# A change to a kernel

A Trainium2 kernel in Tile. Each change is traced through the code before it is run; then its result is given, and at the end why.

## The inputs

From the reference program:

~~~python
kernel_name = 'mk_conv_attn_hybrid_d2_conv_nchw256_68f6f3'
~~~

The reference program's inputs, by name, type and shape:

~~~text
x: float32 [2, 256, 64, 64]
L0_conv_W_in: float32 [256, 512]
L0_conv_conv_w: float32 [256, 4]
L0_conv_conv_b: float32 [256]
L0_conv_W_x: float32 [256, 48]
L0_conv_W_dt: float32 [16, 256]
L0_conv_b_dt: float32 [256]
L0_conv_A_log: float32 [256, 16]
L0_conv_D: float32 [256]
L0_conv_W_out: float32 [256, 256]
L1_attn_ln_gamma: float32 [256]
L1_attn_ln_beta: float32 [256]
L1_attn_f_in_proj_w: float32 [1024, 256]
L1_attn_f_conv_w: float32 [512, 1, 4]
L1_attn_f_conv_b: float32 [512]
L1_attn_f_x_proj_w: float32 [48, 512]
L1_attn_f_dt_proj_w: float32 [512, 16]
L1_attn_f_dt_proj_b: float32 [512]
L1_attn_f_A_log: float32 [512, 16]
L1_attn_f_D: float32 [512]
L1_attn_f_out_proj_w: float32 [256, 512]
L1_attn_b_in_proj_w: float32 [1024, 256]
L1_attn_b_conv_w: float32 [512, 1, 4]
L1_attn_b_conv_b: float32 [512]
L1_attn_b_x_proj_w: float32 [48, 512]
L1_attn_b_dt_proj_w: float32 [512, 16]
L1_attn_b_dt_proj_b: float32 [512]
L1_attn_b_A_log: float32 [512, 16]
L1_attn_b_D: float32 [512]
L1_attn_b_out_proj_w: float32 [256, 512]
L1_ffn_Wr: float32 [256, 8]
L1_ffn_br: float32 [8]
L1_ffn_W1: float32 [8, 256, 256]
L1_ffn_b1: float32 [8, 256]
L1_ffn_g1: float32 [8, 256]
L1_ffn_be1: float32 [8, 256]
L1_ffn_m1: float32 [8, 256]
L1_ffn_v1: float32 [8, 256]
L1_ffn_W2: float32 [8, 256, 256]
L1_ffn_b2: float32 [8, 256]
L1_ffn_g2: float32 [8, 256]
L1_ffn_be2: float32 [8, 256]
L1_ffn_m2: float32 [8, 256]
L1_ffn_v2: float32 [8, 256]
L1_ffn_Wo: float32 [8, 256, 256]
L1_ffn_bo: float32 [8, 256]
~~~

## The kernel

This version passes the check below. Parts that the changes do not touch are left out, as marked.

~~~python
from contextlib import ExitStack
import concourse.bass as bass
import concourse.tile as tile
from concourse import mybir
from concourse.masks import make_identity
from concourse._compat import with_exitstack
F32 = mybir.dt.float32
AF = mybir.ActivationFunctionType
ALU = mybir.AluOpType
AX = mybir.AxisListType
P = 128
NB, C, L = 2, 256, 4096
KC = C // P
T = 512
NCH = L // T
NS = 16
DTR = 16
XC = 64
QN = 8
SG = 4
CG = P // SG
POOL_C = (0, 2, 5)
POOL_HALF = (4, 0)
SUMS = {(0, 0): (-1,), (2, 0): (0, 1), (4, 0): (2, 3), (6, 0): (4,), (7, 0): (5, 6)}
POOL_AT = {0: "b3", 1: "c0 b4", 2: "b5", 3: "c2 b6", 4: "b7", 5: "h4 b8", 6: "c5 b9", 7: "b10"}
HUGE = 1e37
TILES = [(r, col, (col - r) % 2) for r, col in ((0, 0), (1, 1), (0, 1), (1, 0))]
SLOTS = {
    2: dict(xs=(-23, -22), conv=(-20,), dbc=-16, dt=(-14, -13), z=(-10, -9), out=(7, 8)),
    4: dict(
        xs=(-31, -30, -24, -23), conv=(-26, -21), dbc=-17, dt=(-15, -13, -11, -9), z=(-6, -5, -3, -2),
# ... lines 32 to 37 stand in the diff
ACT_ROOM, ACT_BEHIND = 2.6, 1.2
V_CW, V_CB, V_DB, V_D, V_A = 0, 4, 5, 6, 7
NV = V_A + NS
M_B, M_G, M_BE, M_M, M_V = range(5)
class Scan:
    def __init__(self, params, din, batch, layer, flip):
        self.params, self.din, self.nj = params, din, din // P
        self.batch, self.layer, self.flip = batch, layer, flip
    def cols(self, c):
        c = NCH - 1 - c if self.flip else c
        return slice(c * T, (c + 1) * T)
class Slots:
    QUEUES = ("sp", "pe", "act", "dve0", "dve", "pool", "pe2")
    def __init__(self):
        self.at = {}
        self.products, self.acts, self.banks = {}, {}, []
    def count(self, slot, products=0, acts=0, banks=()):
        self.products[slot] = self.products.get(slot, 0) + products
        self.acts[slot + 1] = self.acts.get(slot + 1, 0) + acts
        self.banks.extend((slot, slot + n, 1) for n in banks)
    def put(self, slot, queue, fn):
        self.at.setdefault((slot, queue), []).append(fn)
# ... lines 60 to 63 left out
        for slot in range(first, end):
# ... lines 65 to 67 left out
def hybrid_kernel(ctx: ExitStack, tc: tile.TileContext, a: dict, out: bass.AP):
    nc = tc.nc
    PSUM = bass.MemoryType.PSUM
    DRAM = bass.MemoryType.DRAM
    const = ctx.enter_context(tc.tile_pool(name="const", bufs=1))
    drp = ctx.enter_context(tc.tile_pool(name="drp", bufs=1, space=DRAM))
    ident = const.tile([P, P], F32, name="ident")
    make_identity(nc, ident)
    columns = const.tile([P, 6], F32, name="columns")
    one_col, eps3, eps5, eps10, huge, mean_col = (columns[:, k : k + 1] for k in range(6))
    for column, value in (
        (one_col, 1.0), (eps3, 1e-3), (eps5, 1e-5), (eps10, 1e-10), (huge, HUGE), (mean_col, 1.0 / C),
# ... lines 80 to 95 left out
    t_dram = [drp.tile([P, KC, L], F32, name=f"t_dram{b}") for b in range(NB)]
    n2_dram = [drp.tile([P, NCH, KC, T], F32, name=f"n2_dram{b}") for b in range(NB)]
    nf_dram = [drp.tile([P, NCH, KC, T], F32, name=f"nf_dram{b}") for b in range(NB)]
    sc = const.tile([P, 2, E, KC], F32, name="sc")
    of = const.tile([P, 2, E, KC], F32, name="of")
    wr = const.tile([P, KC, E], F32, name="wr")
    br = const.tile([P, E], F32, name="br")
    early, u_dram, featured = {}, {}, set()
    def rsqrt(dst, src, eps, scale=1.0):
        nc.scalar.activation(dst, src, AF.Ln, bias=eps, scale=scale)
        nc.scalar.activation(dst, dst, AF.Exp, scale=-0.5)
    def over_channels(t):
        return t.rearrange("p (o t) -> p o t", o=1).to_broadcast([P, KC, T])
    with ExitStack() as st:
        wp = st.enter_context(tc.tile_pool(name="wp", bufs=1))
        wk = st.enter_context(tc.tile_pool(name="wk", bufs=1))
        bcp = st.enter_context(tc.tile_pool(name="bcp", bufs=4))
        bcd = st.enter_context(tc.tile_pool(name="bcd", bufs=2, space=DRAM))
        bqp = st.enter_context(tc.tile_pool(name="bqp", bufs=6))
        ps_y = st.enter_context(tc.tile_pool(name="ps_y", bufs=1, space=PSUM))
        ps_d = st.enter_context(tc.tile_pool(name="ps_d", bufs=2, space=PSUM))
        psp = st.enter_context(tc.tile_pool(name="psp", bufs=3, space=PSUM))
        lngb = const.tile([P, 2, KC], F32, name="lngb")
        nc.sync.dma_start(lngb, a["ln_gb"])
        one_row = const.tile([P, 1], F32, name="one_row")
        nc.sync.dma_start(one_row, a["one_row"])
        stack = const.tile([P, CG], F32, name="stack")
        nc.vector.tensor_reduce(
            stack, ident.rearrange("p (c s) -> p c s", s=SG), AX.X, ALU.add
        )
# ... lines 126 to 151 stand in the diff
                w["out"] = wp.tile([P, nj, C], F32, tag="w_out", name=f"w_out_{tag}")
                nc.sync.dma_start(w["out"], job.params["W_out"].rearrange("(j p) n -> p j n", p=P))
            def small():
# ... lines 155 to 160 stand in the diff
                    nc.scalar.mul(
                        w["conv"][:, j, k, :], half, w["vec"][:, j, V_CW + k : V_CW + k + 1]
                    )
            def diagonal(j):
                if j == 0:
                    job.diagonal = wp.tile([P, nj, P], F32, tag="w_d", name=f"w_d_{tag}")
                nc.scalar.mul(
                    job.diagonal[:, j, :].rearrange("p (q c) -> p q c", q=SG),
                    ident.rearrange("p (c q) -> p q c", q=SG), w["vec"][:, j, V_D : V_D + 1],
                )
# ... lines 171 to 188 stand in the diff
            return st6
        def group_norm(st6, jobs_of, tag):
            mv = wk.tile([P, KC, 2], F32, tag="mv", name=f"mv_{tag}")
            for k in range(KC):
                nc.vector.bn_aggr(mv[:, k, :], st6[:, k, :, :].rearrange("p c s -> p (c s)"))
            mean, var = mv[:, :, 0], mv[:, :, 1]
            g16 = wk.tile([P, T], F32, tag="th", name=f"g16_{tag}", bufs=3)
            g16, blk8 = g16[:, : P // 8], g16[:, P : 2 * P]
            nc.vector.tensor_reduce(g16, ident.rearrange("p (g k) -> p g k", k=8), AX.X, ALU.add)
            nc.vector.tensor_scalar(
                blk8.rearrange("p (g k) -> p g k", k=8),
                g16.rearrange("p (g o) -> p g o", o=1).to_broadcast([P, P // 8, 8]),
                1.0 / 8, None, ALU.mult,
            )
            ps = psp.tile([P, T], F32, tag="ps", name=f"gm_{tag}")
            nc.tensor.matmul(ps[:, :KC], blk8, mean, start=True, stop=True)
            dm = wk.tile([P, KC], F32, tag="dm", name=f"dm_{tag}")
            nc.vector.tensor_tensor(dm, mean, ps[:, :KC], ALU.subtract)
            nc.vector.tensor_tensor(dm, dm, dm, ALU.mult)
            nc.vector.tensor_tensor(dm, dm, var, ALU.add)
            nc.tensor.matmul(ps[:, KC : 2 * KC], blk8, dm, start=True, stop=True)
            gs = wp.tile([P, KC], F32, tag="gn_s", name=f"gn_s_{tag}", bufs=2)
            rsqrt(gs, ps[:, KC : 2 * KC], eps5)
            gb = wp.tile([P, KC], F32, tag="gn_b", name=f"gn_b_{tag}", bufs=2)
            nc.vector.scalar_tensor_tensor(gb, ps[:, :KC], -1.0, gs, ALU.mult, ALU.mult)
            jobs_of.gs, jobs_of.gb = gs, gb
        l0 = dict(W_in=a["l0_W_in"], W_x=a["l0_W_x"], W_dt=a["l0_W_dt"], W_out=a["l0_W_out"], vec=a["l0_vec"], bias=a["l0_bias"])
        lf, lb = (
            {k: a[f"{d}_{k}"] for k in ("W_in", "W_x", "W_dt", "W_out", "vec", "bias")} for d in "fb"
        )
        kinds = [(l0, 256, 0, False), (lf, 512, 1, False), (lb, 512, 1, True)]
        jobs = [Scan(p, d, b, layer, flip) for b in range(NB) for p, d, layer, flip in kinds]
        steps = [(job, c) for job in jobs for c in range(NCH)]
        starts = [sum(8 * job.nj for job, _ in steps[:i]) for i in range(len(steps) + 1)]
        cks = [{} for _ in steps]
        tags = [f"{n}_{c}" for n in range(len(jobs)) for c in range(NCH)]
        def norm(i):
# ... lines 226 to 231 stand in the diff
                def load():
                    alloc()
                    nc.sync.dma_start(ck["nx"], n2_dram[b][:, NCH - 1 - c, :, :])
                sl.put(s0 - 44, "sp", load)
                return
            def load_x():
                ck["x"] = wk.tile([P, KC, T], F32, tag="x", name=f"x_{tag}")
                src = t_dram[b] if job.layer else a["x"][b].rearrange("(k p) l -> p k l", p=P)
                nc.sync.dma_start(ck["x"], src[:, :, s])
            if job.layer == 0:
                def scale():
                    alloc()
                    for k in range(KC):
                        nc.scalar.activation(
                            ck["nx"][:, k, :], ck["x"][:, k, :], AF.Identity,
                            bias=job.gb[:, k : k + 1], scale=job.gs[:, k : k + 1],
                        )
                sl.put(s0 - 32, "sp", load_x)
                sl.put(s0 - 25, "act", scale)
                return
            def mean():
                ck["ps"] = psp.tile([P, T], F32, tag="ps", name=f"mean_{tag}")
# ... lines 254 to 257 left out
            def centre():
                ck["cen"] = wk.tile([P, KC, T], F32, tag="cen", name=f"cen_{tag}")
                nc.vector.tensor_tensor(ck["cen"], ck["x"], over_channels(ck["ps"]), ALU.subtract)
            def square():
                alloc()
                nc.scalar.activation(ck["nx"], ck["cen"], AF.Square)
            def variance():
                ck["var"] = psp.tile([P, T], F32, tag="ps", name=f"var_{tag}")
                for k in range(KC):
                    nc.tensor.matmul(
                        ck["var"], mean_w, ck["nx"][:, k, :], start=(k == 0), stop=(k == KC - 1)
                    )
            def roots():
                ck["r1"] = psp.tile([P, T], F32, tag="ps", name=f"r1_{tag}")
                rsqrt(ck["r1"], ck["var"], eps5)
                rsqrt(ck["var"], ck["var"], eps10, scale=1.0 + 1e-5)
            def divide():
                nc.vector.tensor_tensor(ck["nx"], ck["cen"], over_channels(ck["r1"]), ALU.mult)
                nc.vector.tensor_tensor(ck["cen"], ck["cen"], over_channels(ck["var"]), ALU.mult)
            def add():
                nc.gpsimd.tensor_tensor(ck["x"], ck["x"], ck["nx"], ALU.add)
            def affine():
                for k in range(KC):
                    nc.scalar.activation(
                        ck["nx"][:, k, :], ck["cen"][:, k, :], AF.Identity,
                        bias=lngb[:, 1, k : k + 1], scale=lngb[:, 0, k : k + 1],
                    )
# ... lines 285 to 293 stand in the diff
            s0 += 6 if c == 0 else 0
            sl.count(s0 - 44, 2, 0, (1,))
            sl.count(s0 - 43, 0, 1)
            sl.count(s0 - 41, 2, 4, (2,))
            sl.count(s0 - 40, 0, 0, (1,))
            sl.count(s0 - (36 if c else 39), 0, 2.3)
        def in_proj(job, ck, half, j, name):
            ps = psp.tile([P, T], F32, tag="ps", name=name)
# ... lines 302 to 314 stand in the diff
                    ps[0] = in_proj(job, ck, 0, j, f"xs_{tag}_{j}")
                def act():
                    pair = slice(j // 2 * 2, j // 2 * 2 + 2)
                    if j % 2 == 0:
                        ck["xs", j // 2] = wk.tile([P, 2, T + 3], F32, tag="xs", name=f"xs_{tag}_{j}")
                        nc.scalar.copy(ck["xs", j // 2][:, :, 0:3], job.kept[:, pair, :])
                    nc.scalar.copy(ck["xs", j // 2][:, j % 2, 3:], ps[0])
                    if j % 2:
                        nc.scalar.copy(job.kept[:, pair, :], ck["xs", j // 2][:, :, T:])
                return (0, "pe", pe), (1, "act", act)
            def conv(jp):
                v, th = {}, {}
                def pe():
                    for r in range(2):
                        v[r] = psp.tile([P, T], F32, tag="ps", name=f"conv_{tag}_{jp}{r}")
                    for k in range(5):
# ... lines 331 to 337 stand in the diff
                def act(r):
                    j = 2 * jp + r
                    th[r] = wk.tile([P, T], F32, tag="th", name=f"thx_{tag}_{j}", bufs=3)
# ... lines 341 to 349 stand in the diff
                    (2, "dve0", lambda: dve(0)), (3, "dve0", lambda: dve(1)),
                )
            def x_proj():
                v = {}
                def pe():
# ... lines 355 to 366 stand in the diff
                return (0, "pe", pe), (1, "act", act)
            def softplus(j):
                v = {}
# ... lines 370 to 376 stand in the diff
                    nc.scalar.activation(v["dt"], v["ps"], AF.Abs)
                    nc.scalar.activation(v["dt"], v["dt"], AF.Exp, scale=-1.0)
                    nc.scalar.activation(v["dt"], v["dt"], AF.Ln, bias=one_col)
                def dve():
                    nc.vector.scalar_tensor_tensor(v["dt"], v["ps"], 0.0, v["dt"], ALU.max, ALU.add)
                def pool():
# ... lines 383 to 390 stand in the diff
                    (0, "pe", pe), (1, "act", act), (2, "dve", dve), (2, "pool", pool),
                    (3, "sp", lambda: store("dt")), (4, "sp", lambda: store("xdt")),
                )
            def gate(j):
                v = {}
                def pe():
                    v["ps"] = in_proj(job, ck, 1, j, f"z_{tag}_{j}")
                def act():
# ... lines 399 to 407 stand in the diff
                for d, queue, fn in work:
# ... lines 409 to 415 stand in the diff
                put(at["dt"][j], softplus(j))
                sl.count(s0 + at["dt"][j], 1, 3, (2,))
                sl.count(s0 + at["z"][j], 2, 1, (2,))
            for jp in range(nj // 2):
                put(at["conv"][jp], conv(jp))
                sl.count(s0 + at["conv"][jp], 5, 1, (1, 2))
# ... lines 422 to 428 stand in the diff
        quads = [
            (i, jp, n) for i, (job, _) in enumerate(steps) for jp in range(job.nj // 2) for n in range(QN)
        ]
        nq = len(quads)
        bq, da, y = {}, {}, {}
        pending, wanted = [], []
        def at(g):
            i, jp, n = quads[g]
            return i, 2 * jp + n // SG, n % SG
        def load_states(i, h, sg):
            t = bcp.tile([P, T], F32, tag=f"bc{h}", name=f"bc{h}_{tags[i]}_{sg}", bufs=4)
            src = cks[i]["bc"][h, sg * SG : (sg + 1) * SG, :]
# ... lines 441 to 443 left out
            cks[i]["bc", h, sg] = t
        def load_rep(i, key, j):
            t = wk.tile([P, SG, T], F32, tag=f"r{key}", name=f"r{key}_{tags[i]}_{j}", bufs=2)
            src = cks[i]["rep", key, j].rearrange("(c o q) t -> c o (q t)", o=1, q=SG)
# ... lines 448 to 450 left out
            cks[i]["r" + key, j] = t
            if key == "dt":
# ... lines 453 to 457 left out
        def emit_cut(i, j):
            t, job = cks[i]["rdt", j], steps[i][0]
            a0 = cks[i]["a0", j] = wk.tile([P, 2, SG], F32, tag="a0", name=f"a0_{tags[i]}_{j}", bufs=2)
            for k in range(2):
                q = 2 * k + 1
                nc.scalar.activation(
                    a0[:, k, :], job.w["a"][:, j, q * SG : (q + 1) * SG], AF.Exp, scale=t[:, q, 0:1]
                )
            nc.scalar.activation(t[:, 1::2, 0], t[:, 1::2, 0], AF.Identity, scale=0.0, bias=huge)
        def load_later(i):
            for sg, (b, c) in enumerate(((-12, -6), (-10, -2), (-8, -2), (-6, 0))):
                pending.append((starts[i] + b, ("bc",), lambda sg=sg: load_states(i, 0, sg), i))
                pending.append((starts[i] + c, ("bc",), lambda sg=sg: load_states(i, 1, sg), i))
            for j in range(steps[i][0].nj):
                for key, off in (("xdt", (-10, -12)[j % 2]), ("dt", -9)):
                    pending.append(
                        (starts[i] + 8 * j + off, ("rep", key, j), lambda j=j, key=key: load_rep(i, key, j), i)
                    )
            pending.sort(key=lambda p: p[0])
# ... lines 477 to 481 left out
        def want_b(*gs):
            wanted.extend(g for g in gs if g < nq)
            while wanted:
                i, j, sg = at(wanted[0])
                if ("bc", 0, sg) not in cks[i] or ("rxdt", j) not in cks[i]:
# ... lines 487 to 490 left out
        def emit_b(g):
# ... lines 492 to 494 left out
            nc.gpsimd.tensor_tensor(bq[g], ck["rxdt", j], over_groups(ck["bc", 0, sg]), ALU.mult)
        def emit_decay(g, h):
# ... lines 497 to 500 left out
            da[g, h] = ps_d.tile([P, 2, T], F32, tag="da", name=f"da_{g}_{h}")
            for k in range(2):
                q = 2 * h + k
                nc.scalar.activation(
                    da[g, h][:, k, :], cks[i]["rdt", j][:, q, :], AF.Exp,
                    scale=steps[i][0].w["a"][:, j, q * SG + sg : q * SG + sg + 1],
                )
        def emit_join(g, h):
# ... lines 509 to 511 left out
            if c:
                nc.scalar.activation(
                    bq[g][:, q, 0:1], job.h[:, j, sg, q : q + 1], AF.Identity,
                    scale=cks[i]["a0", j][:, h, sg : sg + 1], bias=bq[g][:, q, 0:1],
# ... lines 516 to 519 left out
        def emit_scan(g, h):
# ... lines 521 to 524 left out
            nc.vector.tensor_tensor_scan(
                b if on_pool(g, h) else d, d, b,
                job.h[:, j, sg, 2 * h : 2 * h + 1] if c else 0.0, ALU.mult, ALU.add,
            )
        def emit_times_c(g, h):
            i, j, sg = at(g)
            d, two = da[g, h], slice(2 * h, 2 * h + 2)
            nc.vector.tensor_tensor(
                bq[g][:, two, :], d,
                cks[i]["bc", 1, sg].rearrange("p (o t) -> p o t", o=1).to_broadcast([P, 2, T]), ALU.mult,
            )
        def emit_carry(g, h):
            i, j, sg = at(g)
            d, two = da.pop((g, h)), slice(2 * h, 2 * h + 2)
            if not on_pool(g, h):
                nc.scalar.copy(steps[i][0].h[:, j, sg, two], d[:, :, T - 1])
        def emit_times_c_quad(g, groups=SG):
# ... lines 542 to 544 left out
            nc.gpsimd.tensor_tensor(
                b, b,
                cks[i]["bc", 1, sg].rearrange("p (o t) -> p o t", o=1).to_broadcast([P, groups, T]), ALU.mult,
# ... lines 548 to 555 left out
        def emit_skip(i, j):
            y[i, j] = ps_y.tile([P, T], F32, tag="y", name=f"y_{i}_{j}")
            nc.tensor.matmul(
                y[i, j], steps[i][0].diagonal[:, j, :], cks[i]["xc", j], start=True, stop=False
            )
        def emit_gate(i, j):
            sz = cks[i]["sz", j]
            nc.vector.scalar_tensor_tensor(sz, y.pop((i, j)), 0.5, sz, ALU.mult, ALU.mult)
# ... lines 564 to 574 left out
                v[m] = psp.tile([P, T], F32, tag="ps", name=f"o_{tag}_{m}")
# ... lines 576 to 593 left out
        def features(b, c, v, s0):
            featured.add((b, c))
            def mean():
                v["ps"] = psp.tile([P, T], F32, tag="ps", name=f"fmean_{b}{c}")
# ... lines 598 to 608 left out
            def variance():
# ... lines 610 to 614 left out
            def divide():
# ... lines 616 to 626 left out
        def scales():
            v, s0 = {}, starts[2]
            def load():
                v["bn"] = wk.tile([P, T], F32, tag="th", name="bn", bufs=3)
# ... lines 631 to 636 left out
            def shift():
                bn = v["bn"]
                nc.vector.tensor_tensor(sc, sc, bn[:, :, M_G], ALU.mult)
                nc.vector.tensor_tensor(of, bn[:, :, M_B], bn[:, :, M_M], ALU.subtract)
                nc.vector.tensor_tensor(of, of, sc, ALU.mult)
                nc.vector.tensor_tensor(of, of, bn[:, :, M_BE], ALU.add)
                nc.vector.tensor_scalar(wr, wr, 1.0 / NB, None, ALU.mult)
            sl.put(s0 - 17, "sp", load)
            sl.put(s0 - 12, "act", lambda: rsqrt(sc, v["bn"][:, :, M_V], eps3))
            sl.put(s0 - 11, "dve", shift)
        def experts():
            last = 2 * nq + 15
            banks = sorted(sl.banks, key=lambda r: r[0])
# ... lines 650 to 656 left out
            def sums_in(slot):
                n, h = divmod(slot % 16, 2)
                return 1.25 * len(SUMS.get((n, h), ())) + (1 if (n, h) in ((2, 0), (6, 0)) else 0)
# ... lines 660 to 662 left out
            def follows(l):
# ... lines 664 to 669 left out
                elif k:
# ... lines 671 to 673 left out
                if any(n >= len(times[w]) for w, n, _ in waits):
                    return None
                return max([todo[k][0] + 3] + [times[w][n] + d for w, n, d in waits])
            for slot in range(last):
                behind = max(0.0, behind) + sl.products.get(slot, 0) + sums_in(slot) - PE_ROOM
                act_behind = max(0.0, act_behind) + sl.acts.get(slot + 1, 0) - ACT_ROOM
                for l in (2, 1, 1, 0, 0):
                    at = follows(l)
                    if at is None or slot < at:
# ... lines 683 to 694 left out
        def emit_experts(put):
            ew, before = {}, {}
            def layer(x, dst, l, m, e, key):
                def pe():
                    ps = key["ps", l, m] = psp.tile([P, T], F32, tag="ps", name=f"e{l}{m}_{key['tag']}")
                    for k in range(KC):
                        nc.tensor.matmul(
                            ps, ew[l][:, k, m * P : (m + 1) * P], key[x][:, k, :],
                            start=(k == 0), stop=(k == KC - 1),
                        )
                def act():
                    if dst not in key:
                        key[dst] = wk.tile([P, KC, T], F32, tag=f"e{dst}", name=f"e{dst}_{key['tag']}")
                    if l == 2:
                        nc.scalar.copy(key[dst][:, m, :], key["ps", l, m])
                    else:
                        nc.scalar.activation(
                            key[dst][:, m, :], key["ps", l, m], AF.Relu,
                            bias=of[:, l, e, m : m + 1], scale=sc[:, l, e, m : m + 1],
                        )
                return pe, act
            def load_w(l, e, tag):
                ew[l] = wk.tile([P, KC, C], F32, tag=f"ew{l}", name=f"ew{l}_{tag}")
                nc.sync.dma_start(ew[l], a[("W1", "W2", "Wo")[l]][e].rearrange("(k p) n -> p k n", p=P))
            n = {}
            def load_n(b, c):
                n[b, c] = wk.tile([P, KC, T], F32, tag="en", name=f"en_{b}{c}")
                nc.sync.dma_start(n[b, c], nf_dram[b][:, c, :, :])
            def store(b, c, e, key, by):
                u = u_dram[b, c, e] = drp.tile([P, KC, T], F32, name=f"u_{b}{c}{e}")
                by.dma_start(u, key["u"])
            for b, c, e, times in put:
                key = {"tag": f"{b}{c}_{e}"}
                early[b, c] = e + 1
                if e == 0:
                    at = max(before.get(0, 0) + 3, min(r[0] for r in ready if r[1:] == (b, c)))
                    sl.put(at, "sp", lambda b=b, c=c: load_n(b, c))
                sl.put(times[0], "pe2", lambda b=b, c=c, key=key: key.update(n=n[b, c]))
                for l, (x, dst) in enumerate((("n", "h1"), ("h1", "h2"), ("h2", "u"))):
                    at = before.get(l, times[0] - 6) + 3
                    sl.put(at, "sp", lambda l=l, e=e, key=key: load_w(l, e, key["tag"]))
                    for m in range(KC):
                        slot = before[l] = times[l * KC + m]
                        pe, act = layer(x, dst, l, m, e, key)
# ... lines 739 to 741 left out
                queue = "pool" if times[-1] + 3 > 2 * nq - 8 else "sp"
                sl.put(times[-1] + 3, queue, lambda b=b, c=c, e=e, key=key, by=by: store(b, c, e, key, by))
        ready = []
        st6 = stats_of(0)
        for q in range(4):
# ... lines 747 to 749 left out
            )
            for k in range(KC):
                for h in range(2):
                    nc.vector.bn_stats(st6[:, k, 2 * q + h, :], t[:, k, h, :])
        group_norm(st6, jobs[0], "0")
        for i in range(len(steps)):
            norm(i)
            prepare(i)
            load_later(i)
            finish(i)
        scales()
        experts()
        st6 = stats_of(1)
# ... lines 763 to 769 stand in the diff
            def stat():
                for k in range(KC):
                    nc.vector.bn_stats(st6[:, k, n, :], v["x"][:, k, :])
# ... lines 773 to 780 stand in the diff
        emit_decay(0, 0)
        in_order()
        done = []
        for g in range(nq):
            i, jp, n = quads[g]
            for h in range(2):
                slot = 2 * g + h
                sl.run(slot, "sp")
                flush(slot)
                if (n, h) in ((2, 0), (6, 0)):
                    emit_skip(i, 2 * jp + n // SG)
                sl.run(slot, "pe")
                for m in SUMS.get((n, h), ()):
# ... lines 794 to 809 left out
                if h == 0:
                    for what in POOL_AT.get(n, "").split():
# ... lines 812 to 814 left out
                        elif what[0] == "h":
# ... lines 816 to 822 left out
        emit_gate(i, steps[i][0].nj - 1)
        sl.run_all(2 * nq, 2 * nq + 24)
        assert not sl.at
    with ExitStack() as st:
# ... lines 827 to 832 left out
        first = {(b, i): early.get((b, i), 0) for b in range(NB) for i in range(NCH)}
        rest, whole = [], []
        for i in range(NCH - 1, -1, -1):
            (whole if all(first[b, i] == E for b in range(NB)) else rest).append(i)
        rest.sort(key=lambda i: sum(first[b, i] for b in range(NB)))
        def load_n(i):
            if (0, i) in n:
                return
            for b in range(NB):
# ... lines 842 to 847 left out
        def layer_norm(i):
            for b in range(NB):
# ... lines 850 to 852 left out
                mean = psp.tile([P, T], F32, tag="ps", name=f"mean_m{i}{b}")
# ... lines 854 to 858 left out
                var = psp.tile([P, T], F32, tag="ps", name=f"var_m{i}{b}")
# ... lines 860 to 863 left out
                nc.vector.tensor_tensor(v, v, over_channels(r), ALU.mult)
        def both(i):
            n["sum", i] = mk.tile([P, KC, T], F32, tag="nm", name=f"nm_{i}", bufs=1)
            nc.gpsimd.tensor_tensor(n["sum", i], n[0, i], n[1, i], ALU.add)
        def logits(i):
            lt = psp.tile([P, q, E], F32, tag="ps", name=f"lt_{i}")
# ... lines 870 to 876 left out
            nc.vector.tensor_tensor(
                w, lt, br.rearrange("p (o e) -> p o e", o=1).to_broadcast([P, q, E]), ALU.add
# ... lines 879 to 886 left out
            nc.vector.tensor_reduce(sm, w, AX.X, ALU.add)
            nc.vector.reciprocal(sm, sm)
            nc.vector.tensor_tensor(w, w, over_experts(sm), ALU.mult)
        def spread(i):
            pt = psp.tile([P, T], F32, tag="ps", name=f"wt_{i}")
# ... lines 892 to 895 left out
            w_dram = drp.tile([E, T], F32, name=f"w_dram{i}")
# ... lines 897 to 903 left out
        def load_x(i):
            for b in range(NB):
                x[b, i] = mk.tile([P, KC, T], F32, tag="x", name=f"x_{i}{b}", bufs=6)
                nc.sync.dma_start(x[b, i], t_dram[b][:, :, i * T : (i + 1) * T])
        def bias(i):
            bi = mk.tile([P, KC, T], F32, tag="bi", name=f"bi_{i}", bufs=1)
            for m in range(KC):
                ps = psp.tile([P, T], F32, tag="ps", name=f"bi_{i}_{m}")
                nc.tensor.matmul(ps, bo[:, m * P : (m + 1) * P], wts[i], start=True, stop=True)
                nc.scalar.copy(bi[:, m, :], ps)
            for b in range(NB):
                nc.gpsimd.tensor_tensor(x[b, i], x[b, i], bi, ALU.add)
# ... lines 916 to 933 left out
        order = sorted(range(E), key=lambda e: e < first[NB - 1, rest[0]])
        def load_w(name, e):
            we[name, e] = mw.tile([P, KC, C], F32, name=f"{name}_{e}")
            nc.sync.dma_start(we[name, e], a[name][e].rearrange("(k p) n -> p k n", p=P))
        def layer(x, l, e, tag):
            h = mk.tile([P, KC, T], F32, tag=f"h{l}", name=f"h{l}_{tag}", bufs=2 + 2 * l)
            for m in range(KC):
                ps = psp.tile([P, T], F32, tag="ps", name=f"hp{l}_{tag}_{m}")
# ... lines 942 to 946 left out
                nc.scalar.activation(
                    h[:, m, :], ps, AF.Relu,
                    bias=of[:, l, e, m : m + 1], scale=sc[:, l, e, m : m + 1],
                )
            return h
        def weigh(b, i, e, h):
            nc.vector.tensor_tensor(h, h, over_channels(wb[i][:, e, :]), ALU.mult)
        def last_layer(b, i, e, h):
# ... lines 955 to 963 left out
            if ends:
                nc.vector.tensor_tensor(x[b, i], y[b, i], x[b, i], ALU.add)
                store(b, i)
        pairs = [
            (b, i, e) for i in rest
            for e in (order if i == rest[0] else range(E)) for b in range(NB) if e >= first[b, i]
        ]
        side = {i: [] for i in rest}
        for at, i in enumerate(rest):
# ... lines 973 to 977 left out
            ahead = []
            for j in whole[at : at + 1] + after:
                ahead += routes(j)
            every = max(1, len(now) // max(1, len(ahead)))
            while now or ahead:
                work += ahead[:1] + now[:every]
                ahead, now = ahead[1:], now[every:]
# ... lines 985 to 996 left out
        waiting = []
        done = {i: 0 for i in rest}
        count = {i: sum(p[1] == i for p in pairs) for i in rest}
        for at, (b, i, e) in enumerate(pairs):
# ... lines 1001 to 1003 left out
            h = layer(n[b, i], 0, e, f"{i}_{e}_{b}")
            h = layer(h, 1, e, f"{i}_{e}_{b}")
            if at == 0:
                logits(i)
            elif at == 1:
                spread(i)
            for p in {0: [], 1: [], 2: waiting[:1], 3: waiting[1:]}.get(at, waiting[-1:]):
# ... lines 1011 to 1024 left out
def kernel(**inputs):
# ... lines 1026 to 1029 left out
    def parts(v):
        v = v.reshape(-1, P, *v.shape[1:])
        return np.ascontiguousarray(np.swapaxes(v, 0, 1))
    def tiled(din):
        o = np.empty(din, np.int64)
        for jp in range(din // (2 * P)):
            for r, col, j in TILES:
                at, of = (2 * jp + r) * P + 64 * col, (2 * jp + j) * P + 64 * r
                o[at : at + 64] = np.arange(of, of + 64)
        return o
    def summed(din):
        return tiled(din).reshape(-1, CG, SG).swapaxes(1, 2).reshape(-1)
    def z_last(w):
        din = w.shape[1] // 2
        return np.concatenate([w[:, :din], w[:, din:][:, summed(din)]], axis=1)
    def vec(conv_w, conv_b, dt_b, D, A_log):
        o = tiled(len(D))
        conv_b, dt_b, D, A_log = conv_b[o], dt_b[o], D[o], A_log[summed(len(D))]
        cols = [conv_w.reshape(-1, 4), conv_b[:, None], dt_b[:, None], D[:, None]]
        nj = A_log.shape[0] // P
        decay = A_log.reshape(nj, SG, CG, NS // SG, SG).transpose(2, 4, 0, 1, 3).reshape(P, nj, NS)
        return np.concatenate([parts(np.concatenate(cols, axis=1)), decay], axis=2)
    def x_cols(w):
        w = w[tiled(w.shape[0])]
        o = np.zeros((w.shape[0], XC), w.dtype)
        o[:, :DTR] = w[:, :DTR]
        o[:, DTR + 1 : DTR + 1 + 2 * NS] = w[:, DTR:]
        return o
    def dt_rows(w, b):
        w, b = w[:, tiled(w.shape[1])], b[tiled(w.shape[1])]
        o = np.zeros((XC, w.shape[1]), w.dtype)
        o[:DTR] = w
        o[DTR] = b
        return o
    arrays = {"x": g["x"].reshape(NB, C, L)}
    def bias_row(b):
        o = np.zeros((P, len(b) // P, P // 2), b.dtype)
# ... lines 1067 to 1073 stand in the diff
    arrays["l0_W_x"] = x_cols(l0["W_x"])
    arrays["l0_W_dt"] = dt_rows(l0["W_dt"], l0["b_dt"])
    arrays["l0_bias"] = bias_row(l0["conv_b"])
    arrays["l0_vec"] = vec(l0["conv_w"], l0["conv_b"], l0["b_dt"], l0["D"], l0["A_log"])
    for d in "fb":
        l1 = {k[10:]: v for k, v in g.items() if k.startswith(f"L1_attn_{d}_")}
        arrays[f"{d}_W_in"] = z_last(l1["in_proj_w"].T)
        arrays[f"{d}_W_x"] = x_cols(l1["x_proj_w"].T)
        arrays[f"{d}_W_dt"] = dt_rows(l1["dt_proj_w"].T, l1["dt_proj_b"])
        arrays[f"{d}_W_out"] = l1["out_proj_w"].T[summed(l1["out_proj_w"].shape[1])]
        arrays[f"{d}_bias"] = bias_row(l1["conv_b"])
        arrays[f"{d}_vec"] = vec(l1["conv_w"], l1["conv_b"], l1["dt_proj_b"], l1["D"], l1["A_log"])
    arrays["ln_gb"] = np.stack(
# ... lines 1087 to 1089 left out
    for k in ("Wr", "W1", "W2", "Wo", "bo"):
        arrays[k] = ffn[k]
    arrays["br"] = ffn["br"].reshape(1, E)
    bn = np.stack([np.stack([ffn[f"{n}{l}"] for n in ("b", "g", "be", "m", "v")]) for l in (1, 2)])
    arrays["bn"] = bn.reshape(2, 5, E, KC, P).transpose(4, 0, 1, 2, 3)
    arrays = {f"in_{k}": np.ascontiguousarray(v) for k, v in arrays.items()}
    nc = bacc.Bacc("TRN2", target_bir_lowering=False, num_devices=1)
    aps = {
        k[3:]: nc.dram_tensor(k, v.shape, mybir.dt.from_np(v.dtype), kind="ExternalInput").ap()
        for k, v in arrays.items()
    }
    out = nc.dram_tensor("out_0", (NB, C, L), F32, kind="ExternalOutput").ap()
    with tile.TileContext(nc) as tc:
        hybrid_kernel(tc, aps, out)
    r = run_bass_kernel_spmd(nc, [arrays], core_ids=[0])
    return r.results[0]["out_0"].reshape(g["x"].shape)
~~~

## The check

Each version is built for the chip and then run in the instruction-level simulator with its race detector on. The run must end, and the outputs must be finite and agree with the reference within bounds. A version can fail by a data race, a semaphore race, a deadlock, NaN or inf, wrong values, a read of memory that it has not written, or a refusal by the build. The simulator fills memory that was never written with NaN and refuses most reads of bytes that still belong to an earlier tile. Tile gives a tile its slot at its first write; tiles of one tag take their slots in the order in which the code first writes them, while other ready work may be reordered; a deadlock over slots is found when the kernel is built.

## Change 1, to the kernel above

~~~diff
--- before.py
+++ after.py
@@ -32,6 +32,9 @@
         out=(16, 18),
     ),
 }
+AHEAD = 3
+AHEAD_SLOTS = dict(x=-7, scale=-5, xs=(-1, 0), conv=(2,), dbc=10, dt=(14, 22), z=(-4, 12))
+NARROW_W = {"w_in0": "ew0", "w_in1": "ew1", "w_conv": "eh2"}
 FIRST = -60
 E = 8
 PE_ROOM, PE_BEHIND = 3.8, 2.5
@@ -126,26 +129,37 @@
         half = const.tile([P, P // 2], F32, name="half")
         nc.vector.tensor_reduce(half, ident.rearrange("p (s c) -> p c s", s=2), AX.X, ALU.add)
         nc.vector.tensor_scalar(half, half, 0.5, None, ALU.mult)
+        dbc_rows = const.tile([P, T], F32, name="dbc_rows")
         sl = Slots()
         def load_weights(job, tag, s0):
             nj, w = job.nj, {}
             job.w = w
+            job.matrices = jobs[0].w if job is jobs[AHEAD] else w
+            def weight(key, home, shape, name):
+                if job.layer:
+                    w[key] = wp.tile(shape, F32, tag=home, name=f"{name}_{tag}")
+                elif key == "dt":
+                    w[key] = w["x_dt"][:, nj * XC : nj * XC + shape[1]]
+                elif key == "x":
+                    w["x_dt"] = wk.tile([P, KC * C], F32, tag="ew2", name=f"{name}_{tag}")
+                    w[key] = w["x_dt"][:, : nj * XC].rearrange("p (j n) -> p j n", j=nj)
+                else:
+                    w[key] = wk.tile(shape, F32, tag=NARROW_W[home], name=f"{name}_{tag}")
             def load_small():
                 w["vec"] = wp.tile([P, nj, NV], F32, tag="vec", name=f"vec_{tag}", bufs=2)
                 nc.sync.dma_start(w["vec"], job.params["vec"])
             def load_conv():
-                w["conv"] = wp.tile([P, nj, 5, P // 2], F32, tag="w_conv", name=f"w_conv_{tag}")
+                weight("conv", "w_conv", [P, nj, 5, P // 2], "w_conv")
                 nc.sync.dma_start(w["conv"][:, :, 4, :], job.params["bias"])
             def load_x():
-                w["x"] = wp.tile([P, nj, XC], F32, tag="w_x", name=f"w_x_{tag}")
+                weight("x", "w_x", [P, nj, XC], "w_x")
                 nc.sync.dma_start(w["x"], job.params["W_x"].rearrange("(j p) n -> p j n", p=P))
             def load_dt():
-                w["dt"] = wp.tile([XC, job.din], F32, tag="w_dt", name=f"w_dt_{tag}")
-                nc.sync.dma_start(w["dt"], job.params["W_dt"])
+                weight("dt", "w_dt", [XC, job.din], "w_dt")
+                for rows in range(0, P if job.layer == 0 else XC, XC):
+                    nc.sync.dma_start(w["dt"][rows : rows + XC, :], job.params["W_dt"])
             def load_in(half):
-                w["in", half] = wp.tile(
-                    [P, KC, job.din], F32, tag=f"w_in{half}", name=f"w_in{half}_{tag}"
-                )
+                weight(("in", half), f"w_in{half}", [P, KC, job.din], f"w_in{half}")
                 src = job.params["W_in"].rearrange("(k p) n -> p k n", p=P)
                 nc.sync.dma_start(w["in", half], src[:, :, half * job.din : (half + 1) * job.din])
             def load_out():
@@ -155,6 +169,7 @@
                 w["a"] = wp.tile([P, nj, NS], F32, tag="w_a", name=f"w_a_{tag}", bufs=2)
                 nc.scalar.activation(w["a"], w["vec"][:, :, V_A:], AF.Exp)
                 nc.scalar.mul(w["a"], w["a"], -1.0)
+            def halve():
                 nc.scalar.mul(w["conv"][:, :, 4, :], w["conv"][:, :, 4, :], 0.5)
             def taps(j):
                 for k in range(4):
@@ -171,18 +186,24 @@
             for j in range(nj):
                 sl.put(s0 + 8 * j - 2, "act", lambda j=j: diagonal(j))
             sl.put(s0 - 39, "sp", load_small)
+            sl.put(s0 - 31, "act", small)
+            sl.put(s0 + 19, "sp", load_out)
+            if job is jobs[AHEAD]:
+                return
             sl.put(s0 - 34, "sp", load_conv)
             sl.put(s0 - 30, "sp", load_x)
             sl.put(s0 - 26, "sp", load_dt)
             sl.put(s0 - 36, "sp", lambda: load_in(0))
             sl.put(s0 - 24, "sp", lambda: load_in(1))
-            sl.put(s0 - 31, "act", small)
+            sl.put(s0 - 31, "act", halve)
             for j in range(nj):
                 sl.put(s0 - 31 + j, "act", lambda j=j: taps(j))
-            sl.put(s0 + 19, "sp", load_out)
         def start_job(job, tag):
             job.h = wp.tile([P, job.nj, SG, SG], F32, tag="h_state", name=f"h_state_{tag}", bufs=2)
-            job.kept = wp.tile([P, job.nj, 3], F32, tag="kept", name=f"kept_{tag}")
+            if job is not jobs[AHEAD]:
+                keep(job, "kept", tag)
+        def keep(job, home, tag):
+            job.kept = wp.tile([P, job.nj, 3], F32, tag=home, name=f"kept_{tag}")
             nc.vector.memset(job.kept, 0.0)
         def stats_of(b):
             st6 = wp.tile([P, KC, NCH, nc.vector.BN_STATS_DIM], F32, tag="st6", name=f"st6_{b}")
@@ -226,6 +247,8 @@
             (job, c), ck, tag, s0 = steps[i], cks[i], tags[i], starts[i]
             s = job.cols(c)
             b = job.batch
+            if job is jobs[AHEAD]:
+                return
             def alloc():
                 ck["nx"] = wk.tile([P, KC, T], F32, tag="nx", name=f"nx_{tag}", bufs=2)
             if job.flip:
@@ -285,9 +308,10 @@
             def store():
                 nc.sync.dma_start(n2_dram[b][:, c, :, :], ck["nx"])
                 nc.sync.dma_start(t_dram[b][:, :, s], ck["x"])
+            late = 1 if NCH < i < 2 * NCH else 0
             for d, queue, fn in (
                 (-48, "sp", load_x), (-44, "pe", mean), (-43, "dve", centre), (-42, "act", square),
-                (-41, "pe", variance), (-40, "act", roots), (-39, "dve", divide), (-39, "pool", add),
+                (late - 41, "pe", variance), (late - 40, "act", roots), (late - 39, "dve", divide), (late - 39, "pool", add),
                 (-35 if c else -38, "act", affine), (-34, "sp", store),
             ):
                 sl.put(s0 + d + (6 if c == 0 else 0), queue, fn)
@@ -302,13 +326,43 @@
             for k in range(KC):
                 rhs = ck["nx"][:, k, ::-1] if job.flip else ck["nx"][:, k, :]
                 nc.tensor.matmul(
-                    ps, job.w["in", half][:, k, j * P : (j + 1) * P], rhs,
+                    ps, job.matrices["in", half][:, k, j * P : (j + 1) * P], rhs,
                     start=(k == 0), stop=(k == KC - 1),
                 )
             return ps
         def prepare(i):
             (job, c), ck, tag, s0 = steps[i], cks[i], tags[i], starts[i]
             nj, at = job.nj, SLOTS[job.nj]
+            if NCH < i <= 2 * NCH + 1:
+                at = dict(at, xs=(-31, -29, -24, -23), log=-18)
+            ahead = job is jobs[AHEAD]
+            at_rows = slice(XC, 2 * XC) if ahead else slice(0, XC)
+            def of_chunk(key, j, bufs, home):
+                if not ahead:
+                    ck[key, j] = wk.tile([P, T], F32, tag=key, name=f"{key}_{tag}_{j}", bufs=bufs)
+                else:
+                    if j == 0:
+                        ck[key] = wk.tile([P, KC, T], F32, tag=home, name=f"{key}_{tag}")
+                    ck[key, j] = ck[key][:, j, :]
+                return ck[key, j]
+            def stored(key):
+                ck[key, "d"] = drp.tile([P, KC, T], F32, name=f"{key}d_{tag}")
+                nc.sync.dma_start(ck[key, "d"], ck[key])
+            def loaded(key, j, bufs):
+                ck[key, j] = wk.tile([P, T], F32, tag=key, name=f"{key}_{tag}_{j}", bufs=bufs)
+                nc.sync.dma_start(ck[key, j], ck[key, "d"][:, j, :])
+            def scaled():
+                ck["nx"] = wk.tile([P, KC, T], F32, tag="en", name=f"nx_{tag}")
+                for k in range(KC):
+                    nc.scalar.activation(
+                        ck["nx"][:, k, :], ck["x"][:, k, :], AF.Identity,
+                        bias=job.gb[:, k : k + 1], scale=job.gs[:, k : k + 1],
+                    )
+            def load_x():
+                ck["x"] = wk.tile([P, KC, T], F32, tag="eh1", name=f"x_{tag}")
+                nc.sync.dma_start(
+                    ck["x"], a["x"][job.batch].rearrange("(k p) l -> p k l", p=P)[:, :, job.cols(c)]
+                )
             def xs(j):
                 ps = {}
                 def pe():
@@ -331,7 +385,7 @@
                         for r, col, j in TILES:
                             rows = slice(64 * r, 64 * r + 64)
                             nc.tensor.matmul(
-                                v[r][64 * col : 64 * col + 64, :], job.w["conv"][rows, 2 * jp + j, k, :],
+                                v[r][64 * col : 64 * col + 64, :], job.matrices["conv"][rows, 2 * jp + j, k, :],
                                 ck["xs", jp][rows, j, k : k + T] if k < 4 else one_col[rows, :].to_broadcast([P // 2, T]),
                                 start=(k == 0), stop=(k == 4),
                             )
@@ -341,9 +395,8 @@
                     nc.scalar.activation(th[r], v[r], AF.Tanh)
                 def dve(r):
                     j = 2 * jp + r
-                    ck["xc", j] = wk.tile([P, T], F32, tag="xc", name=f"xc_{tag}_{j}", bufs=6)
                     nc.vector.scalar_tensor_tensor(
-                        ck["xc", j], th[r], 1.0, v[r], ALU.add, ALU.mult
+                        of_chunk("xc", j, 6, "eh1"), th[r], 1.0, v[r], ALU.add, ALU.mult
                     )
                 return (
                     (0, "pe", pe), (1, "act", lambda: act(0)), (2, "act", lambda: act(1)),
@@ -355,12 +408,15 @@
                     v["ps"] = psp.tile([P, T], F32, tag="ps", name=f"dbc_{tag}")
                     for j in range(nj):
                         nc.tensor.matmul(
-                            v["ps"][:XC], job.w["x"][:, j, :], ck["xc", j], start=(j == 0), stop=(j == nj - 1)
+                            v["ps"][at_rows, :], job.matrices["x"][:, j, :], ck["xc", j], start=(j == 0), stop=(j == nj - 1)
                         )
                 def act():
-                    ck["dbc"] = wk.tile([XC, T], F32, tag="dbc", name=f"dbc_{tag}")
-                    nc.scalar.activation(ck["dbc"], v["ps"][:XC], AF.Identity, bias=one_row[:XC])
-                    ck["bc"] = bcd.tile([2, NS, T], F32, tag="bc", name=f"bcd_{tag}")
+                    ck["dbc"] = dbc_rows[at_rows, :]
+                    nc.scalar.activation(ck["dbc"], v["ps"][at_rows, :], AF.Identity, bias=one_row[at_rows])
+                    ck["bc"] = (
+                        drp.tile([2, NS, T], F32, name=f"bcd_{tag}") if ahead
+                        else bcd.tile([2, NS, T], F32, tag="bc", name=f"bcd_{tag}")
+                    )
                     nc.sync.dma_start(
                         ck["bc"].rearrange("h s t -> (h s) t"), ck["dbc"][DTR + 1 : DTR + 1 + 2 * NS, :]
                     )
@@ -370,7 +426,7 @@
                 def pe():
                     v["ps"] = psp.tile([P, T], F32, tag="ps", name=f"dt_{tag}_{j}")
                     nc.tensor.matmul(
-                        v["ps"], job.w["dt"][:, j * P : (j + 1) * P], ck["dbc"], start=True, stop=True
+                        v["ps"], job.matrices["dt"][at_rows, j * P : (j + 1) * P], ck["dbc"], start=True, stop=True
                     )
                 def act():
                     v["dt"] = wk.tile([P, T], F32, tag="th", name=f"sp_{tag}_{j}", bufs=3)
@@ -383,8 +439,9 @@
                     v["xdt"] = wk.tile([P, T], F32, tag="xdt", name=f"xdt_{tag}_{j}", bufs=2)
                     nc.gpsimd.tensor_tensor(v["xdt"], v["dt"], ck["xc", j], ALU.mult)
                 def store(key):
-                    d = ck["rep", key, j] = bcd.tile(
-                        [P, T], F32, tag=f"{key}{j}", name=f"{key}d_{tag}_{j}"
+                    d = ck["rep", key, j] = (
+                        drp.tile([P, T], F32, name=f"{key}d_{tag}_{j}") if ahead
+                        else bcd.tile([P, T], F32, tag=f"{key}{j}", name=f"{key}d_{tag}_{j}")
                     )
                     nc.sync.dma_start(d, v[key])
                 return (
@@ -399,9 +456,8 @@
                     v["th"] = wk.tile([P, T], F32, tag="th", name=f"thz_{tag}_{j}", bufs=3)
                     nc.scalar.activation(v["th"], v["ps"], AF.Tanh, scale=0.5)
                 def dve():
-                    ck["sz", j] = wk.tile([P, T], F32, tag="sz", name=f"sz_{tag}_{j}", bufs=8)
                     nc.vector.scalar_tensor_tensor(
-                        ck["sz", j], v["th"], 1.0, v["ps"], ALU.add, ALU.mult
+                        of_chunk("sz", j, 8, "eu"), v["th"], 1.0, v["ps"], ALU.add, ALU.mult
                     )
                 return (0, "pe", pe), (1, "act", act), (2, "dve", dve)
             def put(slot, work):
@@ -409,7 +465,17 @@
                     sl.put(s0 + slot + d, queue, fn)
             if c == 0:
                 load_weights(job, tag, s0)
-                sl.put(s0 + at["xs"][0], "act", lambda: start_job(job, tag))
+                sl.put(s0 + SLOTS[nj]["xs"][0], "act", lambda: start_job(job, tag))
+            if ahead:
+                for j in range(nj):
+                    sl.put(s0 + 8 * j - 10, "sp", lambda j=j: loaded("xc", j, 6))
+                    sl.put(s0 + 8 * j - 4, "sp", lambda j=j: loaded("sz", j, 8))
+                at, s0 = AHEAD_SLOTS, starts[NCH + 1 + c]
+                if c == 0:
+                    sl.put(s0 + at["xs"][0], "act", lambda: keep(job, "kept_ahead", tag))
+                put(at["x"], [(0, "sp", load_x), (at["scale"] - at["x"], "act", scaled)])
+                put(at["conv"][0] + 5, [(0, "sp", lambda: stored("xc"))])
+                put(at["z"][-1] + 4, [(0, "sp", lambda: stored("sz"))])
             for j in range(nj):
                 put(at["xs"][j], xs(j))
                 sl.count(s0 + at["xs"][j], 2, 1, (1,))
@@ -422,7 +488,7 @@
                 sl.count(s0 + at["conv"][jp] + 1, 0, 1)
             put(at["dbc"], x_proj())
             sl.count(s0 + at["dbc"], nj, 1, (1,))
-            for slot, table in ((at["dt"][0], "natural_log_exp_and_others"), (at["z"][0], "exp_and_others")):
+            for slot, table in () if ahead else ((at.get("log", at["dt"][0]), "natural_log_exp_and_others"), (at["z"][0], "exp_and_others")):
                 put(slot, [(0, "act", lambda table=table: nc.scalar.preload_act_table_set(table))])
             for j in range(nj):
                 put(at["z"][j], gate(j))
@@ -763,7 +829,7 @@
         def chunk_stats(n, s0):
             v = {}
             def load():
-                v["x"] = wk.tile([P, KC, T], F32, tag="x", name=f"xst_{n}")
+                v["x"] = wk.tile([P, KC, T], F32, tag="eu", name=f"xst_{n}")
                 nc.sync.dma_start(
                     v["x"], a["x"][1].rearrange("(k p) l -> p k l", p=P)[:, :, n * T : (n + 1) * T]
                 )
@@ -773,8 +839,8 @@
             sl.put(s0, "sp", load)
             sl.put(s0 + 4, "dve", stat)
         for n in range(NCH):
-            chunk_stats(n, starts[2 * NCH + n // 2] + 16 * (n % 2))
-        sl.put(starts[2 * NCH + 5], "dve", lambda: group_norm(st6, jobs[len(jobs) // NB], "1"))
+            chunk_stats(n, 14 * n + 3)
+        sl.put(starts[NCH] - 11, "dve", lambda: group_norm(st6, jobs[AHEAD], "1"))
         sl.run_all(FIRST, 0)
         flush(0)
         want_b(0, 1, 2)
@@ -1067,7 +1133,7 @@
         o[:: P // 2] = b.reshape(-1, 2, P // 2).transpose(1, 0, 2)
         return o
     arrays["one_row"] = np.zeros((P, 1), np.float32)
-    arrays["one_row"][DTR] = 1.0
+    arrays["one_row"][DTR::XC] = 1.0
     l0 = {k[8:]: v for k, v in g.items() if k.startswith("L0_conv_")}
     arrays["l0_W_in"] = z_last(l0["W_in"])
     arrays["l0_W_out"] = l0["W_out"][summed(l0["W_out"].shape[0])]
~~~

### Trace

1. The hunks in order.
   - Constants: `AHEAD = 3`, `AHEAD_SLOTS`, `NARROW_W`.
   - `dbc_rows`, a const [128,512] tile. `weight()` puts the 256-wide job's matrices in wk tags ew0, ew1, ew2, eh2. `job.matrices` is added, and W_dt is loaded to rows 0 and 64.
   - `halve` is split from `small`, and jobs[3] returns early from its loads. `keep()` takes tag `kept_ahead`.
   - `norm` returns for jobs[3]. `late` moves variance, roots, divide and add one slot.
   - `prepare`: new xs slots, `of_chunk`, `stored`, `loaded`, `scaled`, `load_x` on eh1, en, eu; `at_rows` in x_proj and softplus; drp tiles for bc, dt, xdt.
   - The table preload moves to `log`. Chunk statistics use tag eu at slots 14n+3, with group_norm at `starts[NCH] - 11`. `one_row` gets ones at 16 and 80.

2. Timeline. Jobs 0 and 3 have nj=2 (16 slots a chunk); the others have nj=4 (32). So starts[8]=128, starts[9]=160, starts[16]=384. The ahead chunk c of job 3 runs at `starts[NCH + 1 + c]`: 160 for c=0, 256 for c=3, 384 for c=7. Its real scan is at starts[24+c], from 640 on, so production precedes use.

3. Weights: who writes them under the new names? `job.matrices = jobs[0].w` is bound in prepare(24), after prepare(0) set `jobs[0].w`. For layer 0, `w["x_dt"]` is made at -30: columns 0–127 hold x, 128–383 hold dt (loaded at -26), inside 512. ew0 and ew1 hold [128,2,256], the shape of the expert weights. eh2 needs 640 floats of 1024. Job 3 still loads its own vec, `w["a"]` and W_out. `diagonal` reads only vec, so nothing asks for a missing key.

4. Do other users take these tags while the matrices are live? The last ahead uses are conv at 386, z at 396 and dt at 384+22=406. Expert tiles take ew*, eh*, en, eu only for chunks in `ready`, after features of the backward scan. Step 16's scan occupies 384–415 and its output projection must follow the scan, so features are later than 406. The exact ready lines are left out; the data dependency places them.

5. Operand rules for rows 64–127. x_proj writes `v["ps"][at_rows, :]` with M=64 at partition 64, and dt reads lhsT and rhs both at partition 64 with K=64. The Trainium skill on the tensor engine wants tile positions to match operand starts at 0/32/64/96; 64 fits. W_dt is written to rows 64–127 by the second trip of `for rows in range(0, P ..., XC)`. Bias `one_row[at_rows]` has its one at 80, i.e. row 16 of that half, set by `[DTR::XC]`. The store slice is relative to the half: rows 81–112, as wanted.

6. Could `dbc_rows` be overwritten early? Its halves are distinct partitions, and each step's ACT write to a half follows the earlier matmul and DMA reads in code order; Tile adds the WAR waits. Each half is written before its matmul reads it.

7. The one-buffer homes, relative to ahead s0.
   - eh1: x loaded at -7, read by `scaled` at -5; xc written by dve0 at 4 and 5, stored at 7, last read by pool at 22+2=24; next x at 32-7=25.
   - en: -5 to z at 12; next at 27.
   - eu: gate writes at -2 and 14, stored at 16; next at 30. Chunk statistics end at 14·7+3+4=105, before 158.
   - xs: ahead ACT at 0 and 1, conv PE at 2; the next regular xs ACT is at -31+1, which is ahead slot 2, and pe runs before act in a slot. The regular second conv reads at 11; next ahead write at 32.
   Each tag is first written after its predecessor's last read in the code, so none forms a cycle.

8. Three `ps` banks: does any point need a fourth? Slots are relative to the next regular start.
   - -36 (z0, which is -4 of the step before): z from -6, z from -5, z0: 3.
   - -33: z from -3, z from -2, xs: 3. -30: regular xs plus two conv: 3. -29: two conv plus xs: 3.
   - -21: ahead dbc plus two conv: 3. -20: two conv plus z1: 3. -18: conv r1, z1, dt0: 3.
   - -9: dt from -11, ahead dt1, dt from -9: 3.
   - -8: dt1, dt, variance: 3. -7, roots: dt, var, r1: 3. -6: var, r1, z: 3.
   Without `late`, roots at -8 would meet dt1; the shift closes that. The shift covers i=9..15, the norms beside ahead work, and all have c≠0, so affine at -35 still follows divide at -38, and store at -34 follows add. The projection's evacuation lines are left out; its slots -16 and -14 show at most three with short holds.

9. `th` with three buffers: ahead dt0 holds -17 to -15 and dt1 -9 to -7; regular dt from -11 holds -10 to -8, dt from -9 holds -8 to -6. At most three live, in order.

10. Statistics. group_norm at 117 follows the last bn_stats at 105 and precedes `scaled` at 155. gs and gb have bufs=2, so job 0's survive for its chunk 7. The g16 tile meets one other live th.

11. Carry for the conv: `keep` at ahead slot -1 zeroes `kept_ahead`; xs ACT at 0 reads it and 1 writes the next. Chunks go up in c, so history is right. Job 3 has no tile in tag `kept`.

12. Reloads. `loaded` runs at starts[24+c]+8j-10 and +8j-4, after `stored`, with a DRAM dependency between them. xc with six buffers near step 32: at starts[32]-18 step 31 holds two and step 32 four; step 30's j=1 skip is at -20. Six exactly. The drp tiles carry unique names, as `u_dram` tiles do.

13. Does finish need `ck["x"]`? Tag x had one buffer, and the next chunk's load came at starts+16-32, before any finish, so the passing code cannot keep it there; finish has another source. Its lines are left out.

14. Remaining items. `halve` is queued before `taps(0)` and after load_conv at -34. The preload at -18 precedes the dt0 ACT at -17 and follows z1's tanh at -19. SBUF changes are small: dbc_rows replaces dbc at equal bytes, and kept_ahead is 24 bytes a partition.

15. Weighing: no fault followed. The riskiest new access is ahead dt1's bank beside the norm's roots, closed by `late`; next is eh1's reuse at 24 against 25. The forecast is a pass, with the residual doubt in bank order around unprinted output lines.

Verdict before the run: it passes the check (chance of passing: 82 in 100).

### Result

The version passed the check. It also gave the right result on a Trainium2 chip.

## Why change 1 passed

A near version deadlocked:

~~~text
DeadlockException: Deadlock detected!
Tile dbc_1_2_3822 (needed by I-3823, InstActivation from kernel.py::412) is waiting for a slot of tag 'dbc' of pool 'wk' (bufs=1); all of that tag's slots are held by dbc_3_0_3717.
If the tiles on a line above must be live at the same time, raise bufs= for their tag or give some of them another tag.
  line 1165, in kernel: with tile.TileContext(nc) as tc:
~~~

From that version to this one:

~~~diff
--- before.py
+++ after.py
@@ -130,4 +130,5 @@
         nc.vector.tensor_reduce(half, ident.rearrange("p (s c) -> p c s", s=2), AX.X, ALU.add)
         nc.vector.tensor_scalar(half, half, 0.5, None, ALU.mult)
+        dbc_rows = const.tile([P, T], F32, name="dbc_rows")
         sl = Slots()
         def load_weights(job, tag, s0):
@@ -139,5 +140,5 @@
                     w[key] = wp.tile(shape, F32, tag=home, name=f"{name}_{tag}")
                 elif key == "dt":
-                    w[key] = w["x_dt"][: shape[0], nj * XC : nj * XC + shape[1]]
+                    w[key] = w["x_dt"][:, nj * XC : nj * XC + shape[1]]
                 elif key == "x":
                     w["x_dt"] = wk.tile([P, KC * C], F32, tag="ew2", name=f"{name}_{tag}")
@@ -156,5 +157,6 @@
             def load_dt():
                 weight("dt", "w_dt", [XC, job.din], "w_dt")
-                nc.sync.dma_start(w["dt"], job.params["W_dt"])
+                for rows in range(0, P if job.layer == 0 else XC, XC):
+                    nc.sync.dma_start(w["dt"][rows : rows + XC, :], job.params["W_dt"])
             def load_in(half):
                 weight(("in", half), f"w_in{half}", [P, KC, job.din], f"w_in{half}")
@@ -335,4 +337,5 @@
                 at = dict(at, xs=(-31, -29, -24, -23), log=-18)
             ahead = job is jobs[AHEAD]
+            at_rows = slice(XC, 2 * XC) if ahead else slice(0, XC)
             def of_chunk(key, j, bufs, home):
                 if not ahead:
@@ -406,9 +409,9 @@
                     for j in range(nj):
                         nc.tensor.matmul(
-                            v["ps"][:XC], job.matrices["x"][:, j, :], ck["xc", j], start=(j == 0), stop=(j == nj - 1)
+                            v["ps"][at_rows, :], job.matrices["x"][:, j, :], ck["xc", j], start=(j == 0), stop=(j == nj - 1)
                         )
                 def act():
-                    ck["dbc"] = wk.tile([XC, T], F32, tag="dbc", name=f"dbc_{tag}")
-                    nc.scalar.activation(ck["dbc"], v["ps"][:XC], AF.Identity, bias=one_row[:XC])
+                    ck["dbc"] = dbc_rows[at_rows, :]
+                    nc.scalar.activation(ck["dbc"], v["ps"][at_rows, :], AF.Identity, bias=one_row[at_rows])
                     ck["bc"] = (
                         drp.tile([2, NS, T], F32, name=f"bcd_{tag}") if ahead
@@ -424,5 +427,5 @@
                     v["ps"] = psp.tile([P, T], F32, tag="ps", name=f"dt_{tag}_{j}")
                     nc.tensor.matmul(
-                        v["ps"], job.matrices["dt"][:, j * P : (j + 1) * P], ck["dbc"], start=True, stop=True
+                        v["ps"], job.matrices["dt"][at_rows, j * P : (j + 1) * P], ck["dbc"], start=True, stop=True
                     )
                 def act():
@@ -1131,5 +1134,5 @@
         return o
     arrays["one_row"] = np.zeros((P, 1), np.float32)
-    arrays["one_row"][DTR] = 1.0
+    arrays["one_row"][DTR::XC] = 1.0
     l0 = {k[8:]: v for k, v in g.items() if k.startswith("L0_conv_")}
     arrays["l0_W_in"] = z_last(l0["W_in"])
~~~

The easiest break was the `dbc` rows that ahead work and regular work both need.

Chunk 0 of `jobs[AHEAD]` starts from slot 160. Its x_proj activation is at 171 and its dt matmuls at 174 and 182, so its `dbc` rows are needed from 171 to 182. Step 10 starts at 192; with `dbc=-17` its activation is at 176, and its first two dt matmuls, at -15 and -13, are at 177 and 179.

In the near version both used `wk.tile([XC, T], F32, tag="dbc", ...)` with one slot. The message names the pair: `dbc_1_2_3822` waits while `dbc_3_0_3717` holds it. The rest is read from the code: the slot frees only after the ahead dt matmul at 182. That matmul first-writes a tile of tag `ps`. Step 10's matmuls at 177 and 179 write earlier `ps` tiles in the code, so they must come first, and they need the waiting tile. That is a cycle.

The passing version writes `ck["dbc"] = dbc_rows[at_rows, :]`, a const tile with no slot to wait for. Ahead rows are 64 to 127 and regular rows 0 to 63, so neither overwrites the other between 171 and 182. Within one half, the next write follows the last read in code order.

The other hunks give the upper half its operands: W_dt in rows 64 to 127, a one in row 80, and matmul slices by `at_rows`.

The one held slot of tag `dbc` is in the message; the order of first writes within tag `ps` is the rule given under the check.

The trace in hindsight. The forecast was right. Step 6 decided it: distinct partitions, and each half rewritten after its reads. It did not set down the overlap, an ahead life of 171 to 182 against a regular write at 176, which is why separate halves are needed; step 15 ranked a PSUM bank as the riskiest place instead.

Step 8 is false in "i=9..15, the norms beside ahead work". Norm 9 runs from its load at 112 to its store at 126, while the first ahead load is at 153; only 10 to 15 run beside ahead work. The bank finding is unaffected.

Steps 4, 8 and 13 leaned on left-out lines for features, the output projection and finish. The pass settles those doubts for this version; a kernel without `late` is not run.

To carry over. When work for a later chunk is interleaved with regular work, list for every single-buffer tag both use the slots of first write and last read. If the lives overlap, check whether the instruction whose read frees the slot also first-writes a tile of another tag, such as `ps`, behind an instruction that needs the waiting tile.
